# A change to a kernel

A Trainium2 kernel in raw Bass. Each change is traced through the code before it is run; then its result is given, and at the end why.

## The inputs

From the reference program:

~~~python
kernel_name = 'mk_xattn_seq_d2_seqx_r4_e73dd4'
~~~

The reference program's inputs, by name, type and shape:

~~~text
x: float32 [64, 128, 320]
ctx_768: float32 [64, 128, 192]
L0_xattn_Wq: float32 [320, 320]
L0_xattn_Wk: float32 [192, 320]
L0_xattn_Wv: float32 [192, 320]
L0_xattn_Wq_ca: float32 [4, 320]
L0_xattn_Wk_ca: float32 [192, 320]
L0_xattn_Wv_ca: float32 [192, 320]
L0_xattn_Wout: float32 [320, 320]
L0_xattn_b_out: float32 [320]
L1_xattn_n1_g: float32 [320]
L1_xattn_n1_b: float32 [320]
L1_xattn_q1: float32 [320, 320]
L1_xattn_k1: float32 [320, 320]
L1_xattn_v1: float32 [320, 320]
L1_xattn_o1_w: float32 [320, 320]
L1_xattn_o1_b: float32 [320]
L1_xattn_n2_g: float32 [320]
L1_xattn_n2_b: float32 [320]
L1_xattn_q2: float32 [320, 320]
L1_xattn_k2: float32 [192, 320]
L1_xattn_v2: float32 [192, 320]
L1_xattn_o2_w: float32 [320, 320]
L1_xattn_o2_b: float32 [320]
L1_xattn_n3_g: float32 [320]
L1_xattn_n3_b: float32 [320]
L1_xattn_ff_w1: float32 [320, 2560]
L1_xattn_ff_b1: float32 [2560]
L1_xattn_ff_w2: float32 [1280, 320]
L1_xattn_ff_b2: float32 [320]
~~~

## The kernel

This version passes the check below. Parts that the changes do not touch are left out, as marked.

~~~python
import concourse.bass as bass
from concourse import mybir
from contextlib import ExitStack
B, S, H, C = 64, 128, 320, 192
G = 2
STEPS = B // G
GS = G * S
T4 = 4
KEYS0 = S - T4
HEADS0, HEADS1 = 8, 20
D0, D1 = H // HEADS0, H // HEADS1
FF = 4 * H
FFT = FF // 128
EPS = 1e-5
J_BANKS = 4
CH0 = (120, 120, 80)
CH1 = (128, 128, 64)
# ... lines 18 to 28 stand in the diff
W_EXP = 14
WAIT_BASE = 48
# ... lines 31 to 36 stand in the diff
ATT_UNITS = (UNITS0, UNITS0, UNITS1, UNITS1)
KEYS = (S, KEYS0, S, S)
ALL_UNITS = [(att, b, u) for att in range(4) for b in range(G) for u in range(len(ATT_UNITS[att]))]
UNITS_STEP = len(ALL_UNITS)
STREAMS = ((0, 12), (12, 22), (22, 32))
# ... lines 42 to 44 left out
    att, b, u = ALL_UNITS[n]
# ... lines 46 to 48 left out
def stream_jobs(first, end, pre=None, mid=None, post=None):
    jobs = []
# ... lines 51 to 57 left out
def fft(t):
    return (f"ff{t}", 1, "AV")
def one(name, who):
    return (name, 1, who)
PRE1 = {4: [one("vca", "V")], 5: [one("XT2_1", "AV")], 7: [one("caT0", "V")], 10: [one("caT1", "V")], 11: [("Q2ca", 3, "A")],
# ... lines 63 to 79 stand in the diff
TAIL = [one("XT2_1", "AV")] + [fft(t) for t in range(FFT)] + [one("y0", "V"), one("y1", "V")]
class Jobs:
    def __init__(self, table, whole=None):
# ... lines 83 to 85 left out
        at = dict(self.skipped)
        self.at, self.mode, self.by_number = {}, {}, []
# ... lines 88 to 104 left out
    def take(self, jobs, name, k=0):
        assert jobs.number(name, k, self.who) == self.next, (self.who, name, k, self.next)
        self.next += 1
LOOP_JOBS = Jobs(BODY)
# ... lines 109 to 115 stand in the diff
        if k < 0:
            return None
        m, nums = HEAD_JOBS.by_number[k]
        back = 0
    elif n >= J_BANKS:
        m, nums = jobs.by_number[n - J_BANKS]
        back = 0
    else:
        at = max(k for k in range(PER["J"]) if k % J_BANKS == n % J_BANKS)
        m, nums = LOOP_JOBS.by_number[at]
        back = 1
    who = "V" if "V" in m else "A"
    return back, who, nums[who]
def build(nc, d, out):
    dt = mybir.dt
    f32, f16 = dt.float32, dt.float16
    ALU, ACT, AX = mybir.AluOpType, mybir.ActivationFunctionType, mybir.AxisListType
    ctx, staging = ExitStack(), ExitStack()
    with ctx:
        def sb(name, shape, dtype=f32):
            return ctx.enter_context(nc.sbuf_tensor(name, shape, dtype))
# ... lines 137 to 143 stand in the diff
        w_ff2 = sb("w_ff2", [128, FFT, H])
        w_qca = sb("w_qca", [T4, H])
        w16 = {n: sb("w16_" + n, [128, 2, 3, 2 * FF if n == "ff_w1" else H], f16) for n in MATSN}
        ident = sb("ident", [128, 128])
        mask0 = sb("mask0", [120, 3])
        mask1 = sb("mask1", [128, 8])
        mask_self = sb("mask_self", [128, 8])
# ... lines 151 to 157 stand in the diff
        v_b = sb("v_b", [1, H])
        one_row = sb("one_row", [1, S])
        one_col = sb("one_col", [128, 1])
        eps = sb("eps", [128, 1])
        minus_half = sb("minus_half", [128, 1])
        waited = sb("waited", [128, 1])
# ... lines 164 to 170 stand in the diff
        VX = sb("VX", [128, G, HEADS0, 2, D0 + 1], f16)
        V1 = sb("V1", [128, G, HEADS1, 2, D1 + 1], f16)
        V2 = sb("V2", [128, G, HEADS1, 2, D1 + 1], f16)
        X3 = sb("X3", [128, G, H])
        hT3 = sb("hT3", [128, 5, GS], f16)
        raw = {n: staging.enter_context(nc.sbuf_tensor("raw_" + n, [128, 3, 2 * FF if n == "ff_w1" else H], f32))
               for n in MATSN}
        staging.close()
        xT = sb("xT", [120, 3, GS])
        cT = sb("cT", [96, 2, GS])
        caG = sb("caG", [T4, GS])
        xin = sb("xin", [128, G, H])
        HS = xin
        carep = sb("carep", [96, 2, G, HEADS0, T4])
        QA, QB = sb("QA", [128, 3, GS]), sb("QB", [128, 3, GS])
        KA, KB = sb("KA", [128, 3, GS]), sb("KB", [128, 3, GS])
# ... lines 187 to 190 left out
        rden = sb("rden", [128, HEADS1])
        O = sb("O", [128, G, 3 * S])
        XH = O
        xrest = sb("xrest", [128, G, H])
        hT = sb("hT", [128, 3, GS])
        hTn = sb("hTn", [128, 5, GS], f16)
        kca = sb("kca", [120, 3, G, 3, T4])
        vca = sb("vca", [64, H])
# ... lines 199 to 208 stand in the diff
        m4 = sb("m4", [128, G * HEADS0])
        p4T = sb("p4T", [64, 128])
        X = sb("X", [128, G, H])
        stats = sb("stats", [128, G, 6])
# ... lines 213 to 215 left out
        F = sb("F", [128, FFT, GS])
# ... lines 217 to 219 left out
        raw_loaded = {n: sem("raw_loaded_" + n) for n in MATSN}
# ... lines 221 to 226 left out
        j_full = sem("j_full")
        a_done = sem("a_done")
        v_done = sem("v_done")
        s_full, s_max, s_exp = sem("s_full"), sem("s_max"), sem("s_exp")
        o_full, o_done = sem("o_full"), sem("o_done")
# ... lines 232 to 234 left out
        ext_ready, diag_ready, factor_ready = sem("ext_ready"), sem("diag_ready"), sem("factor_ready")
        dve_done, pool_done = sem("dve_done"), sem("pool_done")
# ... lines 237 to 244 stand in the diff
        for t, n in ((w_qca, "Wq_ca"), (mask0, "mask0"), (mask1, "mask1"), (maskv, "maskv"), (bias, "bias"),
                     (ff_b, "ff_b")):
            src = d[n]
# ... lines 248 to 252 left out
        def _(sp):
            def load_step(i):
                for k, r in enumerate(CH0):
                    sp.dma_start(xT[0:r, k, :], d["xT"][i, AT0[k]:AT0[k] + r, :]).then_inc(step_loaded, 16)
# ... lines 257 to 260 left out
            def load_next(i):
                sp.wait_ge(v_done, done(i, LOOP_JOBS.number("K2T2", 0, "V"), "V"))
                load_step(i + 1)
            for dst, n in ((ident[:, :], "ident"), (ln_b[:, :, :], "ln_b"), (ln_g[:, :, :], "ln_g")):
                sp.dma_start(dst, d[n]).then_inc(stored, 16)
# ... lines 266 to 286 left out
            def link(i, ins):
                links[0] += 1
                ins.then_inc(pool_done, 1)
                ahead = isinstance(i, int)
                pool.wait_ge(pool_done, links[0] if ahead else i * POOL_LINKS + POOL_HEAD_LINKS + links[0])
# ... lines 292 to 368 left out
        def _(act):
            order = Order("A")
            def bank_of(i, jobs, name, k=0):
                order.take(jobs, name, k)
                n = jobs.number(name, k)
                act.wait_ge(j_full, done(i, n, "J"))
                return j_bank[n % J_BANKS]
            def copy_chunk(i, jobs, name, k, dst, rows, shift=None):
                bank = bank_of(i, jobs, name, 0 if name[-1].isdigit() else k)
                r = rows[k]
                if shift is None:
                    nc.scalar.activation(dst[0:r, k, :], bank[0:r, 0:GS], ACT.Copy).then_inc(a_done, 1)
                else:
                    nc.scalar.activation(dst[0:r, k, :], bank[0:r, 0:GS], ACT.Identity,
                                         bias=qk_b[0:r, shift + k:shift + k + 1]).then_inc(a_done, 1)
            def copy_chunks(i, jobs, name, dst, rows, shift=None):
                for k in range(3):
                    copy_chunk(i, jobs, name, k, dst, rows, shift)
            def first_part(i, name, b, dst, heads, e, f):
# ... lines 388 to 398 stand in the diff
                    act.wait_ge(v_done, done(i, jobs.number(f"ff{t - 2}", 0, "V"), "V"))
                nc.scalar.activation(gate[:, t % 2, :], bank[:, 0:GS], ACT.Gelu, scale=scale[:, 1:2],
                                     bias=ff_b[:, FFT + t:FFT + t + 1]).then_inc(a_done, 1)
            def stream(i, first, end, pre, post):
                for x in range(first, end + 3):
                    for step in pre.get(x, ()):
                        step()
                    if first + 2 <= x < end + 2:
                        n = x - 2
                        att, _, u = ALL_UNITS[n]
                        m, keys = ATT_UNITS[att][u][2], KEYS[att]
                        bank = bank_of(i, LOOP_JOBS, f"T{n}")
                        nc.scalar.activation(PT[0:keys, n % 2, 0, 0:m * S], bank[0:keys, 0:m * S], ACT.Copy,
                                             scale=P_SCALE).then_inc(a_done, 1)
                    if x < end:
                        att, _, u = ALL_UNITS[x]
                        m, keys = ATT_UNITS[att][u][2], KEYS[att]
                        act.wait_ge(s_max, i * UNITS_STEP + x + 1)
                        for h in range(m):
                            last = nc.scalar.activation(
                                P[:, x % 3, h * keys:(h + 1) * keys], s_bank[x % 3][:, h * keys:(h + 1) * keys],
                                ACT.Exp, bias=nmax[:, x % 3, h:h + 1])
                        last.then_inc(s_exp, 1)
                    for step in post.get(x, ()):
                        step()
# ... lines 424 to 429 left out
            nc.scalar.activation(primed[:, :], eps[:, :], ACT.Copy).then_inc(a_done, HEAD_JOBS.skipped["A"])
            act.wait_ge(scale_ready, 1)
            for n in MATSN:
                for k in range(3):
                    nc.scalar.activation(w16[n][:, 0, k, :], raw[n][:, k, :], ACT.Copy,
                                         scale=gains[:, NORM_OF[n], k:k + 1]).then_inc(high_ready, 1)
# ... lines 436 to 439 left out
            with act.Fori(0, STEPS) as i:
# ... lines 441 to 443 left out
                stream(i, *STREAMS[0], {
                    5: [lambda: high_blocks(i, "XT2_1", hT3, 1)],
                    11: [lambda: copy_chunks(i, L, "Q2ca", QB, CH0)],
                    12: [lambda: exp4(i)],
                    14: [lambda: gelu(i, L, 1)]}, {
# ... lines 449 to 455 stand in the diff
                high_blocks(i, "XT0_1", hTn, 1)
                gelu(i, L, 9)
                load_exp_table()
# ... lines 459 to 473 stand in the diff
            order.restart()
            high_blocks(STEPS, "XT2_1", hT3, 1, TAIL_JOBS)
# ... lines 476 to 478 left out
        def _(dve):
            order = Order("V")
            links = [0]
            def link(i, ins):
                links[0] += 1
                ins.then_inc(dve_done, 1)
                ahead = isinstance(i, int) and i < 0
                dve.wait_ge(dve_done, links[0] if ahead else HEAD_LINKS + i * STEP_LINKS + links[0])
            def bank_of(i, jobs, name, k=0):
                order.take(jobs, name, k)
                n = jobs.number(name, k)
                if jobs.mode[name] == "AV":
                    dve.wait_ge(a_done, done(i, jobs.number(name, k, "A"), "A"))
                else:
                    dve.wait_ge(j_full, done(i, n, "J"))
                return j_bank[n % J_BANKS]
            def copy_chunk(i, jobs, name, k, dst, rows, shifted=False):
                bank = bank_of(i, jobs, name, 0 if name[-1].isdigit() else k)
                r = rows[k]
                if shifted:
                    nc.vector.tensor_scalar(dst[0:r, k, :], bank[0:r, 0:GS], qk_b[0:r, k:k + 1], None,
                                            ALU.add).then_inc(v_done, 1)
                else:
                    nc.vector.tensor_copy(dst[0:r, k, :], bank[0:r, 0:GS]).then_inc(v_done, 1)
# ... lines 503 to 505 left out
            def low_part(i, name, b, dst, heads, e, f):
                bank = bank_of(i, LOOP_JOBS, f"{name}_{b}")
                nc.vector.scalar_tensor_tensor(
                    out=dst[:, b, :, 1, 0:e], in0=bank[:, 0:H].rearrange("p (h e) -> p h e", h=heads),
                    scalar=factor[:, f:f + 1], in1=dst[:, b, :, 0, 0:e], op0=ALU.mult, op1=ALU.subtract)\
                    .then_inc(v_done, 1)
# ... lines 512 to 514 left out
            def extremes(rows, c, src, axis):
                nc.vector.tensor_reduce(ext_wide[0:rows, c:c + 1], src, axis=axis, op=ALU.max)
                return nc.vector.tensor_reduce(ext_wide[0:rows, c + 1:c + 2], src, axis=axis, op=ALU.min, negate=True)
# ... lines 518 to 520 left out
            def extremes_context(i):
                link(i - 1, extremes(96, 2, cT[:, :, :], AX.XY))
                nc.vector.tensor_copy(ext_wide[0:96, 4:6], ext_wide[0:96, 2:4]).then_inc(ext_ready, 1)
            def diagonal(i, jobs):
# ... lines 525 to 539 stand in the diff
                link(i, nc.vector.tensor_scalar(bits, bits, 0x7F800000, None, ALU.bitwise_and))
                link(i, nc.vector.tensor_scalar(bits, bits, -1, 254 << 23, ALU.mult, ALU.add))
                nc.vector.tensor_scalar(factor[:, :], factor[:, :], 2.0 ** V_EXP, None, ALU.mult)\
                    .then_inc(factor_ready, 1)
            def copy_hT(i, name, b, rows):
                bank = bank_of(i, LOOP_JOBS, name)
                nc.vector.tensor_copy(hT[0:rows[0], 0:2, b * S:(b + 1) * S],
# ... lines 547 to 561 stand in the diff
                if att == FIRST:
                    dve.wait_ge(xb_ready, i * (4 * G) + b + 1)
                dve.wait_ge(o_full, i * (4 * G) + att * G + b + 1)
                o = o_bank[:, 0:heads * (e + 1)].rearrange("p (h e) -> p h e", h=heads)
                link(i, nc.vector.reciprocal(rden[:, 0:heads].unsqueeze(2), o[:, :, e:e + 1]))
                nc.vector.tensor_tensor(dst[:, b, 0:H].rearrange("p (h e) -> p h e", h=heads), o[:, :, 0:e],
                                        rden[:, 0:heads].unsqueeze(2).to_broadcast([128, heads, e]), ALU.mult)\
                    .then_inc(o_done, 1)
            def stream(i, first, end, pre, mid, post):
                for x in range(first, end + 3):
                    for step in pre.get(x, ()):
                        step()
                    if x < end:
                        att, _, u = ALL_UNITS[x]
                        m, keys = ATT_UNITS[att][u][2], KEYS[att]
                        dve.wait_ge(s_full, i * UNITS_STEP + x + 1)
                        nc.vector.tensor_reduce(nmax[:, x % 3, 0:m],
                                                s_bank[x % 3][:, 0:m * keys].rearrange("p (h s) -> p h s", h=m),
                                                axis=AX.X, op=ALU.max, negate=True).then_inc(s_max, 1)
                    for step in mid.get(x, ()):
                        step()
                    if first + 2 <= x < end + 2:
                        n = x - 2
                        att, _, u = ALL_UNITS[n]
                        m, keys = ATT_UNITS[att][u][2], KEYS[att]
                        bank = bank_of(i, LOOP_JOBS, f"T{n}")
                        nc.vector.scalar_tensor_tensor(
                            out=PT[0:keys, n % 2, 1, 0:m * S], in0=bank[0:keys, 0:m * S], scalar=P_SCALE,
                            in1=PT[0:keys, n % 2, 0, 0:m * S], op0=ALU.mult, op1=ALU.subtract).then_inc(v_done, 1)
                    for step in post.get(x, ()):
                        step()
                    if x >= first + 3:
                        att, b, u = ALL_UNITS[x - 3]
                        if u == len(ATT_UNITS[att]) - 1:
                            normalise(i, att, b)
            def residual(i, j, b):
                name = f"outM{j}_{b}"
                bank = bank_of(i, LOOP_JOBS, name)
                dst = X3 if j == 2 else X
# ... lines 601 to 607 stand in the diff
                nc.vector.bn_aggr(mv[:, b, :], stats[:, b, :]).then_inc(var_ready, 1)
            def norm(i, j, b):
                src = X3 if j == 2 else X
# ... lines 611 to 613 left out
                nc.vector.tensor_scalar(XH[:, b, H:3 * S], src[:, b, 2 * S:H], mv[:, b, 0:1], rstd[:, b, :],
                                        ALU.subtract, ALU.mult).then_inc(xh_ready, 1)
            def ff(i, jobs, t):
                bank = bank_of(i, jobs, f"ff{t}")
                nc.vector.scalar_tensor_tensor(out=F[:, t, :], in0=bank[:, GS:2 * GS], scalar=ff_b[:, t:t + 1],
                                               in1=gate[:, t % 2, :], op0=ALU.add, op1=ALU.mult).then_inc(v_done, 1)
            def result(i, jobs, b, biases):
                bank = bank_of(i, jobs, f"y{b}")
                dve.wait_ge(xb_ready, i * (4 * G) + biases + b + 1)
                nc.vector.scalar_tensor_tensor(out=X3[:, b, :], in0=bank[:, 0:H], scalar=scale[:, 1:2],
                                               in1=X3[:, b, :], op0=ALU.mult, op1=ALU.add).then_inc(v_done, 1)
            def repeat_tokens(i):
                dve.wait_ge(step_loaded, i * LOADS_STEP + LOADS_STEP)
                for k in range(2):
                    last = nc.vector.tensor_copy(
# ... lines 629 to 721 left out
            nc.vector.tensor_copy(waited[:, :], eps[:, :]).then_inc(v_done, HEAD_JOBS.skipped["V"])
            nc.vector.memset(XH[:, :, :], 0.0).then_inc(xh_ready, 1)
            order.restart(HEAD_JOBS.skipped["V"])
# ... lines 725 to 730 stand in the diff
            diagonal(-1, HEAD_JOBS)
# ... lines 732 to 736 left out
            with dve.Fori(0, STEPS) as i:
# ... lines 738 to 741 left out
                stream(i, *STREAMS[0], {
# ... lines 743 to 749 left out
                    6: [lambda: ones_column(V0, HEADS0, D0, factor[:, F0:F0 + 1]),
# ... lines 751 to 756 stand in the diff
                for b in range(G):
                    bank = bank_of(i, L, "hs2", b)
# ... lines 759 to 765 stand in the diff
                for b in range(G):
# ... lines 767 to 771 left out
                low_blocks(i, "XT0_1", hTn, 1)
                ff(i, L, 9)
                copy_chunks(i, L, "K1T", KA, CH1, True)
# ... lines 775 to 781 stand in the diff
                         lambda: low_part(i, "V2", 0, V2, HEADS1, D1, F2)]})
                norm(i, 1, 0)
# ... lines 784 to 790 stand in the diff
                norm(i, 1, 1)
                extremes_x(i + 1)
                low_blocks(i, "XT1_1", hTn, 1)
                extremes_context(i + 1)
                result(i, L, 1, G)
# ... lines 796 to 806 stand in the diff
                norm(i, 2, 1)
                assert order.next == PER["V"]
                assert links[0] == STEP_LINKS, links[0]
# ... lines 810 to 816 left out
        def _(pe):
            filled = [0]
            def mm(o, lhsT, rhs, start=True, stop=True):
                return nc.tensor.matmul(o, lhsT, rhs, start=start, stop=stop)
            def j_next(i, jobs, name, k=0):
                n = jobs.number(name, k)
                assert n == filled[0], name
                filled[0] += 1
                before = last_on_bank(jobs, n)
                if before is not None:
                    back, who, number = before
                    pe.wait_ge(v_done if who == "V" else a_done, done(i - back, number, who))
                return j_bank[n % J_BANKS]
# ... lines 830 to 844 left out
            def natural(bank, wn, rows_k, src, b):
                for k, rk in enumerate(rows_k):
                    last = mm(bank[:, 0:H], src[0:rk, k, b * S:(b + 1) * S], w[wn][0:rk, k, :],
                              k == 0, k == len(rows_k) - 1)
                return last
            def turn(i, name, src, b, at, rows, jobs=LOOP_JOBS):
                bank = j_next(i, jobs, name)
                for k, r in enumerate(rows):
                    last = nc.tensor.transpose(bank[0:r, k * S:(k + 1) * S], src[:, b, at[k]:at[k] + r], ident[:, :])
                last.then_inc(j_full, 1)
# ... lines 855 to 888 left out
            def stream(i, first, end, pre, mid, post, queries):
                for x in range(first, end + 3):
# ... lines 891 to 920 left out
                    if x >= first + 3:
# ... lines 922 to 925 left out
                        V, e, hc = ((VX, D0, HC0), (V0, D0, HC0), (V1, D1, HC1), (V2, D1, HC1))[att]
                        if u == 0:
# ... lines 928 to 931 left out
                            if att * G + b:
                                pe.wait_ge(o_done, i * (4 * G) + att * G + b)
                        v_job_done(i, LOOP_JOBS, f"T{n}")
                        for h in range(m):
                            head = sum(hc[:c]) + h0 + h
                            for y, (pp, vp) in enumerate(PV_PASSES):
                                last = mm(o_bank[:, head * (e + 1):(head + 1) * (e + 1)],
                                          PT[0:keys, n % 2, pp, h * S:(h + 1) * S], V[0:keys, b, head, vp, :],
                                          y == 0, y == len(PV_PASSES) - 1)
                        if u == len(ATT_UNITS[att]) - 1:
                            last.then_inc(o_full, 1)
            def queries_ready(i, name):
                def wait(c):
                    n = LOOP_JOBS.number(f"{name}{c}" if f"{name}{c}" in LOOP_JOBS.at else name,
# ... lines 946 to 958 stand in the diff
            def turn_norm(i, j, b):
                pe.wait_ge(xh_ready, i * (3 * G) + j * G + b + 2)
                turn(i, f"XT{j}_{b}", XH, b, AT1, (S, S, S))
            def ff(i, jobs, t):
# ... lines 963 to 966 left out
                transposed16(bank[:, GS:2 * GS], "ff_w1", hT3, t * 128, 128).then_inc(j_full, 1)
            def ff_products(bank, b, t0, t1):
                for t in range(t0, t1):
                    last = mm(bank[:, 0:H], F[:, t, b * S:(b + 1) * S], w_ff2[:, t, :], t == 0, t == FFT - 1)
                return last
            def ff_out(i, jobs, b):
# ... lines 973 to 975 left out
                ff_products(bank, b, 0, FFT).then_inc(j_full, 1)
            def extremes_turned(i, jobs):
                bank = j_next(i, jobs, "mT")
                pe.wait_ge(ext_ready, i + 2)
                nc.tensor.transpose(bank[:, 0:128], ext_wide[:, :], ident[:, :]).then_inc(j_full, 1)
# ... lines 981 to 987 stand in the diff
            def scores4(i):
                bank = j_next(i, LOOP_JOBS, "s4")
                queries_ready(i, "Q2ca")(2)
                for b in range(G):
                    for c, r in enumerate(CH0):
                        at = (b * HEADS0 + sum(HC0[:c])) * T4
                        last = mm(bank[:, at:at + HC0[c] * T4], QB[0:r, c, b * S:(b + 1) * S],
                                  kca[0:r, c, b, 0:HC0[c], :].rearrange("p h t -> p (h t)"))
                last.then_inc(j_full, 1)
# ... lines 997 to 1003 left out
            pe.wait_ge(raw_loaded["v1"], 16)
            for k, rk in enumerate(CH1):
                mm(j_bank[1][0:1, 0:H], ln_b[0:rk, 0, k:k + 1], raw["v1"][0:rk, k, :], k == 0, k == 2)
            pe.wait_ge(raw_loaded["ff_w1"], 16)
            def ff_shifts(t0, t1):
                for t in range(t0, t1):
                    for k, rk in enumerate(CH1):
                        last = mm(j_bank[0][:, 16 + t:17 + t], raw["ff_w1"][0:rk, k, t * 128:(t + 1) * 128],
# ... lines 1012 to 1014 left out
            nc.tensor.transpose(j_bank[2][0:1, 0:128], amax_one_each[:, 2:3], ident[:, :]).then_inc(amax_turned, 1)
            pe.wait_ge(amax_one, 1)
            mm(j_bank[3][:, 0:1], one_row[:, :], amax_row[:, :]).then_inc(amax_all, 1)
            ff_shifts(0, 2 * FFT).then_inc(shifts_ready, 1)
            nc.tensor.transpose(j_bank[2][0:1, 0:128], amax_one_each[:, 2:3], ident[:, :])\
                .then_inc(j_full, HEAD_JOBS.skipped["J"])
# ... lines 1021 to 1029 left out
            pe.wait_ge(a_done, PER["A"])
            pe.wait_ge(v_done, PER["V"])
            with pe.Fori(0, STEPS) as i:
                L = LOOP_JOBS
                filled[0] = 0
# ... lines 1035 to 1042 stand in the diff
                    2: [lambda: token_keys(i, L)]}, {
                    6: [lambda: values(i, "V0", 0, "Wv")],
# ... lines 1045 to 1049 left out
                nc.tensor.transpose(j_next(i, L, "p4T")[:, 0:128], p4_wide[:, :, :].rearrange("p q t -> p (q t)"),
                                    ident[:, :]).then_inc(j_full, 1)
                ff(i, L, 3)
                v_job_done(i, L, "p4T")
                for b in range(G):
                    rows = slice(b * HEADS0 * T4, (b + 1) * HEADS0 * T4)
                    mm(j_next(i, L, "hs2", b)[:, 0:H], p4T[rows, :], vca[rows, :]).then_inc(j_full, 1)
# ... lines 1057 to 1066 stand in the diff
                ff(i, L, 8)
                turn_norm(i, 0, 1)
# ... lines 1069 to 1071 left out
                for b in range(G):
                    bank = j_next(i, L, f"V1_{b}")
                    for x, (blk, part, rows) in enumerate(PASSES):
                        mm(bank[:, 0:H], hTn[:, blk, b * S:(b + 1) * S], w16["v1"][:, part, rows, :], x == 0, False)
# ... lines 1076 to 1092 stand in the diff
                turn_norm(i, 1, 1)
                j_next(i, L, "y1")
                ff_products(bank, 1, 7, FFT).then_inc(j_full, 1)
                v_job_done(i, L, "XT1_1")
                chunk16(i, "Q2T0", 0, "q2", hTn)
                extremes_turned(i, L)
                chunk16(i, "Q2T1", 1, "q2", hTn)
# ... lines 1100 to 1117 stand in the diff
            filled[0] = 0
            turn_last(STEPS, TAIL_JOBS)
# ... lines 1120 to 1123 left out
def kernel(**inputs):
# ... lines 1125 to 1130 left out
    arrays = {
        "x": x,
        "xT": x.transpose(0, 3, 1, 2).reshape(STEPS + 1, H, GS),
        "cT": c.transpose(0, 3, 1, 2).reshape(STEPS + 1, C, GS),
# ... lines 1135 to 1141 stand in the diff
    def chunked(v):
        out = np.zeros((128, 3), v.dtype)
        for k, r in enumerate(CH1):
            out[:r, k] = v[AT1[k]:AT1[k] + r]
# ... lines 1146 to 1152 stand in the diff
    arrays["mask0"] = (np.arange(120)[:, None] // D0 == np.arange(3)).astype(np.float32) * np.float32(D0 ** -0.5)
    arrays["mask1"] = (np.arange(128)[:, None] // D1 == np.arange(8)).astype(np.float32) * np.float32(D1 ** -0.5)
    arrays["maskv"] = (np.arange(64)[:, None] // T4 % HEADS0 == np.arange(H) // D0).astype(np.float32)
    nc = bacc.Bacc("TRN2", target_bir_lowering=False, num_devices=1)
    arrays = {n: np.ascontiguousarray(a) for n, a in arrays.items()}
# ... lines 1158 to 1163 left out
~~~

## The check

Each version is built for the chip and then run in the instruction-level simulator with its race detector on. The run must end, and the outputs must be finite and agree with the reference within bounds. A version can fail by a data race, a semaphore race, a deadlock, NaN or inf, wrong values, a read of memory that it has not written, or a refusal by the build. The simulator fills memory that was never written with NaN and refuses most reads of bytes that still belong to an earlier tile.

## Change 1, to the kernel above

~~~diff
--- before.py
+++ after.py
@@ -18,11 +18,10 @@
 CHC = (96, 96)
 AT0, AT1 = (0, 120, 240), (0, 128, 256)
 HC0, HC1 = (3, 3, 2), (8, 8, 4)
-MATS0 = ("Wq", "Wout")
-MATS1 = ("o1_w", "o2_w")
+MATS0 = ("Wq",)
 MATSC = ("Wk", "Wv", "Wk_ca", "Wv_ca", "k2", "v2")
-MATSN = ("q1", "k1", "v1", "q2", "ff_w1")
-NORM_OF = {"q1": 0, "k1": 0, "v1": 0, "q2": 1, "ff_w1": 2}
+MATSN = ("q1", "k1", "v1", "q2", "ff_w1", "Wout", "o1_w", "o2_w")
+NORM_OF = {"q1": 0, "k1": 0, "v1": 0, "q2": 1, "ff_w1": 2, "Wout": 3, "o1_w": 3, "o2_w": 3}
 PASSES = ((0, 0, 0), (0, 1, 0), (3, 0, 0), (1, 0, 1), (1, 1, 1), (4, 0, 1), (2, 0, 2), (2, 1, 2))
 P_SCALE = 16384.0
 X_SCALE = 1024.0
@@ -31,6 +30,7 @@
 PV_PASSES = ((0, 0), (0, 1), (1, 0))
 V_EXP = 14
 FX, F0, F2, F1 = range(4)
+OUT_COLUMN = (0, 2, 1)
 UNITS0 = ((0, 0, 3), (1, 0, 3), (2, 0, 2))
 UNITS1 = ((0, 0, 4), (0, 4, 4), (1, 0, 4), (1, 4, 4), (2, 0, 4))
 CA, FIRST, SELF, CROSS = range(4)
@@ -63,17 +63,17 @@
         12: [one("s4", "V")], 14: [fft(1)]}
 MID1 = {2: [one("kca", "V")]}
 POST1 = {6: [one("V0_0", "AV")], 9: [one("V0_1", "AV")], 12: [fft(0)]}
-WINDOW1 = [fft(2), one("p4T", "V"), fft(3), ("hs2", G, "V"), fft(4), one("outT0_0", "V"), one("outT0_1", "V"), fft(5),
+WINDOW1 = [fft(2), one("p4T", "V"), fft(3), ("hs2", G, "V"), fft(4), one("outT0_0", "AV"), one("outT0_1", "AV"), fft(5),
            one("outM0_0", "V"), one("outM0_1", "V"), fft(6), fft(7), one("XT0_0", "AV"), fft(8), one("XT0_1", "AV"),
            fft(9), ("K1T", 3, "V"), one("V1_0", "AV"), one("V1_1", "AV"), ("Q1T", 3, "A")]
-PRE2 = {22: [one("outT1_0", "V")], 23: [one("V2_1", "AV")], 24: [one("outM1_0", "V")]}
+PRE2 = {22: [one("outT1_0", "AV")], 23: [one("V2_1", "AV")], 24: [one("outM1_0", "V")]}
 POST2 = {20: [one("V2_0", "AV")]}
-WINDOW2 = [one("K2T0", "V"), one("K2T1", "V"), one("K2T2", "V"), one("outT1_1", "V"), one("y0", "V"),
+WINDOW2 = [one("K2T0", "V"), one("K2T1", "V"), one("K2T2", "V"), one("outT1_1", "AV"), one("y0", "V"),
            one("outM1_1", "V"), one("XT1_0", "AV"), one("XT1_1", "AV"), one("y1", "V"), one("Q2T0", "A"),
            one("mT", "V"), one("Q2T1", "A"), one("mB", "V"), one("Q2T2", "A")]
-PRE3 = {32: [one("outT2_0", "V"), one("K0T1", "V")], 33: [one("Q0T0", "A")], 34: [one("outM2_0", "V")]}
+PRE3 = {32: [one("outT2_0", "AV"), one("K0T1", "V")], 33: [one("Q0T0", "A")], 34: [one("outM2_0", "V")]}
 POST3 = {30: [one("K0T0", "V")]}
-WINDOW3 = [("q1ca", 3, "A"), one("Q0T1", "A"), one("outT2_1", "V"), one("K0T2", "V"), one("outM2_1", "V"),
+WINDOW3 = [("q1ca", 3, "A"), one("Q0T1", "A"), one("outT2_1", "AV"), one("K0T2", "V"), one("outM2_1", "V"),
            one("XT2_0", "AV"), one("Q0T2", "A")]
 BODY = (stream_jobs(*STREAMS[0], PRE1, MID1, POST1) + WINDOW1 + stream_jobs(*STREAMS[1], PRE2, None, POST2) + WINDOW2
         + stream_jobs(*STREAMS[2], PRE3, None, POST3) + WINDOW3)
@@ -109,7 +109,7 @@
 HEAD_JOBS = Jobs(START, BODY)
 TAIL_JOBS = Jobs(TAIL)
 PER = LOOP_JOBS.total
-HEAD_LINKS, STEP_LINKS = 18, 22
+HEAD_LINKS, STEP_LINKS = 19, 25
 def last_on_bank(jobs, n):
     if jobs is HEAD_JOBS:
         k = n - HEAD_JOBS.skipped["J"] - J_BANKS
@@ -137,7 +137,7 @@
         def sem(name):
             return ctx.enter_context(nc.semaphore(name))
         w = {}
-        for n in MATS0 + MATS1:
+        for n in MATS0:
             w[n] = sb("w_" + n, [128, 3, H])
         for n in MATSC:
             w[n] = sb("w_" + n, [96, 2, H])
@@ -151,7 +151,7 @@
         mask_cross = sb("mask_cross", [128, 8])
         maskv = sb("maskv", [64, H])
         bias = sb("bias", [128, 4, H])
-        ln_g = sb("ln_g", [128, 3, 3])
+        ln_g = sb("ln_g", [128, 4, 3])
         ln_b = sb("ln_b", [128, 3, 3])
         ff_b = sb("ff_b", [128, 2 * FFT])
         qk_b = sb("qk_b", [128, 9])
@@ -164,7 +164,7 @@
         primed = sb("primed", [128, 1])
         amax = sb("amax", [128, len(MATSN), 2, 3])
         amax_one_each = sb("amax_one_each", [128, 3])
-        gains = sb("gains", [128, 3, 3])
+        gains = sb("gains", [128, 4, 3])
         amax_row = sb("amax_row", [1, 1])
         scale = sb("scale", [128, 3])
         V0 = sb("V0", [128, G, HEADS0, 2, D0 + 1], f16)
@@ -199,10 +199,12 @@
         ext_wide = sb("ext_wide", [128, 128])
         ones_square = sb("ones_square", [128, 128])
         emax = sb("emax", [128, 1])
-        diag = sb("diag", [128, 12])
-        sizes = sb("sizes", [128, 6])
+        diag = sb("diag", [128, 14])
+        sizes = sb("sizes", [128, 7])
         bound_mul, bound_add = sb("bound_mul", [128, 4]), sb("bound_add", [128, 4])
         factor = sb("factor", [128, 4])
+        out_factor = sb("out_factor", [128, 3])
+        out_inverse = sb("out_inverse", [128, 3])
         one1 = sb("one1", [128, 1])
         p4_wide = sb("p4", [128, S // T4, T4])
         p4 = p4_wide[:, 0:G * HEADS0, :]
@@ -237,8 +239,8 @@
         def done(i, number, who):
             return (i + 1) * PER[who] + number + 1
         loads = []
-        for n in MATS0 + MATS1 + MATSC:
-            rows = CH0 if n in MATS0 else CH1 if n in MATS1 else CHC
+        for n in MATS0 + MATSC:
+            rows = CH0 if n in MATS0 else CHC
             for k, r in enumerate(rows):
                 loads.append((w[n][0:r, k, :], d[n][sum(rows[:k]):sum(rows[:k]) + r, :]))
         loads.append((w_ff2[:, :, :], d["ff_w2"].rearrange("(t p) n -> p t n", p=128)))
@@ -388,11 +390,14 @@
                 bank = bank_of(i, LOOP_JOBS, f"{name}_{b}")
                 nc.scalar.activation(dst[:, b, :, 0, 0:e], bank[:, 0:H].rearrange("p (h e) -> p h e", h=heads),
                                      ACT.Copy, scale=factor[:, f:f + 1]).then_inc(a_done, 1)
-            def high_blocks(i, name, dst, b, jobs=LOOP_JOBS):
+            def high_blocks(i, name, dst, b, jobs=LOOP_JOBS, scaled=X_SCALE):
                 bank = bank_of(i, jobs, name)
                 nc.scalar.activation(dst[:, 0:3, b * S:(b + 1) * S],
                                      bank[:, 0:3 * S].rearrange("p (k s) -> p k s", k=3), ACT.Copy,
-                                     scale=X_SCALE).then_inc(a_done, 1)
+                                     scale=scaled).then_inc(a_done, 1)
+            def high_out(i, j, b):
+                c = OUT_COLUMN[j]
+                high_blocks(i, f"outT{j}_{b}", hTn, b, scaled=out_factor[:, c:c + 1])
             def gelu(i, jobs, t):
                 bank = bank_of(i, jobs, f"ff{t}")
                 if t >= 2:
@@ -449,7 +454,11 @@
                     6: [lambda: first_part(i, "V0", 0, V0, HEADS0, D0, F0)],
                     9: [lambda: first_part(i, "V0", 1, V0, HEADS0, D0, F0)],
                     12: [lambda: gelu(i, L, 0)]})
-                for t in range(2, 8):
+                for t in range(2, 5):
+                    gelu(i, L, t)
+                for b in range(G):
+                    high_out(i, 0, b)
+                for t in range(5, 8):
                     gelu(i, L, t)
                 high_blocks(i, "XT0_0", hTn, 0)
                 gelu(i, L, 8)
@@ -459,15 +468,19 @@
                 for b in range(G):
                     first_part(i, "V1", b, V1, HEADS1, D1, F1)
                 copy_chunks(i, L, "Q1T", QB, CH1, 3)
-                stream(i, *STREAMS[1], {23: [lambda: first_part(i, "V2", 1, V2, HEADS1, D1, F2)]},
+                stream(i, *STREAMS[1], {22: [lambda: high_out(i, 1, 0)],
+                                        23: [lambda: first_part(i, "V2", 1, V2, HEADS1, D1, F2)]},
                        {20: [lambda: first_part(i, "V2", 0, V2, HEADS1, D1, F2)]})
+                high_out(i, 1, 1)
                 high_blocks(i, "XT1_0", hTn, 0)
                 high_blocks(i, "XT1_1", hTn, 1)
                 for c in range(3):
                     copy_chunk(i, L, f"Q2T{c}", c, QA, CH1, 6)
-                stream(i, *STREAMS[2], {33: [lambda: copy_chunk(i, L, "Q0T0", 0, QA, CH0)]}, {})
+                stream(i, *STREAMS[2], {32: [lambda: high_out(i, 2, 0)],
+                                        33: [lambda: copy_chunk(i, L, "Q0T0", 0, QA, CH0)]}, {})
                 copy_chunks(i, L, "q1ca", QB, CH0)
                 copy_chunk(i, L, "Q0T1", 1, QA, CH0)
+                high_out(i, 2, 1)
                 high_blocks(i, "XT2_0", hT3, 0)
                 copy_chunk(i, L, "Q0T2", 2, QA, CH0)
                 assert order.next == PER["A"]
@@ -525,15 +538,16 @@
                 bank = bank_of(i, jobs, "mT")
                 nc.vector.tensor_reduce(emax[:, :], bank[:, 0:128], axis=AX.X, op=ALU.max).then_inc(v_done, 1)
                 dve.wait_ge(v_done, done(i, jobs.number("mT", 0, "V"), "V"))
-                nc.vector.tensor_scalar(diag[:, :], ident[:, 0:12], emax[:, 0:1], None, ALU.mult)\
+                nc.vector.tensor_scalar(diag[:, :], ident[:, 0:14], emax[:, 0:1], None, ALU.mult)\
                     .then_inc(diag_ready, 1)
             def factors(i, jobs):
                 bank = bank_of(i, jobs, "mB")
-                pairs = bank[:, 0:12].rearrange("p (q t) -> p q t", t=2)
+                pairs = bank[:, 0:14].rearrange("p (q t) -> p q t", t=2)
                 nc.vector.tensor_reduce(sizes[:, :], pairs, axis=AX.X, op=ALU.max).then_inc(v_done, 1)
                 dve.wait_ge(v_done, done(i, jobs.number("mB", 0, "V"), "V"))
                 if jobs is HEAD_JOBS:
-                    link(i, nc.vector.tensor_scalar(bound_mul[:, F0:F2 + 1], sizes[:, 4:6], float(C), None, ALU.mult))
+                    link(i, nc.vector.tensor_tensor(sizes[:, 4:5], sizes[:, 4:5], sizes[:, 6:7], ALU.max))
+                    link(i, nc.vector.tensor_scalar(bound_mul[:, F0:F2 + 1], sizes[:, 4:6], 2.0 * C, None, ALU.mult))
                 bits = factor[:, :].bitcast(dt.int32)
                 link(i, nc.vector.tensor_tensor(factor[:, :], sizes[:, 0:4], bound_mul[:, :], ALU.mult))
                 link(i, nc.vector.tensor_tensor(factor[:, :], factor[:, :], bound_add[:, :], ALU.add))
@@ -547,15 +561,26 @@
                                       bank[0:rows[0], 0:2 * S].rearrange("p (k s) -> p k s", k=2))
                 nc.vector.tensor_copy(hT[0:rows[2], 2, b * S:(b + 1) * S],
                                       bank[0:rows[2], 2 * S:3 * S]).then_inc(v_done, 1)
-            def low_blocks(i, name, dst, b, jobs=LOOP_JOBS):
+            def low_blocks(i, name, dst, b, jobs=LOOP_JOBS, scaled=X_SCALE):
                 bank = bank_of(i, jobs, name)
                 s = slice(b * S, (b + 1) * S)
                 nc.vector.scalar_tensor_tensor(
-                    out=dst[:, 3:5, s], in0=bank[:, 0:2 * S].rearrange("p (k s) -> p k s", k=2), scalar=X_SCALE,
+                    out=dst[:, 3:5, s], in0=bank[:, 0:2 * S].rearrange("p (k s) -> p k s", k=2), scalar=scaled,
                     in1=dst[:, 0:2, s], op0=ALU.mult, op1=ALU.subtract)
                 nc.vector.scalar_tensor_tensor(
-                    out=dst[64:128, 2, s], in0=bank[64:128, 2 * S:3 * S], scalar=X_SCALE,
+                    out=dst[64:128, 2, s], in0=bank[64:128, 2 * S:3 * S],
+                    scalar=scaled if isinstance(scaled, float) else scaled[64:128, :],
                     in1=dst[64:128, 2, s], op0=ALU.mult, op1=ALU.subtract).then_inc(v_done, 1)
+            def low_out(i, j, b):
+                c = OUT_COLUMN[j]
+                low_blocks(i, f"outT{j}_{b}", hTn, b, scaled=out_factor[:, c:c + 1])
+            def output_factors(i):
+                nc.vector.tensor_copy(out_factor[:, 0:2], factor[:, F0:F2 + 1])
+                link(i, nc.vector.tensor_copy(out_factor[:, 2:3], one1[:, :]))
+                link(i, nc.vector.tensor_scalar(out_inverse[:, :].bitcast(dt.int32), out_factor[:, :].bitcast(dt.int32),
+                                                -1, 254 << 23, ALU.mult, ALU.add))
+                link(i, nc.vector.tensor_scalar(out_inverse[:, :], out_inverse[:, :], scale[:, 1:2], X_SCALE,
+                                                ALU.mult, ALU.mult))
             def normalise(i, att, b):
                 heads, e = (HEADS0, D0) if att in (CA, FIRST) else (HEADS1, D1)
                 dst = HS if att == FIRST else O
@@ -601,7 +626,9 @@
                 dve.wait_ge(xb_ready, i * (4 * G) + (0, 2 * G, 3 * G)[j] + b + 1)
                 if j == 2 and b == 0:
                     dve.wait_ge(stored, i * (16 * G) + WAIT_BASE)
-                nc.vector.tensor_tensor(dst[:, b, :], bank[:, 0:H], X[:, b, :], ALU.add).then_inc(v_done, 1)
+                c = OUT_COLUMN[j]
+                nc.vector.scalar_tensor_tensor(out=dst[:, b, :], in0=bank[:, 0:H], scalar=out_inverse[:, c:c + 1],
+                                               in1=X[:, b, :], op0=ALU.mult, op1=ALU.add).then_inc(v_done, 1)
                 dve.wait_ge(v_done, done(i, LOOP_JOBS.number(name, 0, "V"), "V"))
                 link(i, nc.vector.bn_stats(stats[:, b, :], dst[:, b, :]))
                 nc.vector.tensor_copy(waited[:, :], eps[:, :])
@@ -725,6 +752,7 @@
             extremes(1, 6, v_b[:, :], AX.X)
             extremes(96, 8, w["Wv"][:, :, :], AX.XY)
             extremes(96, 10, w["v2"][:, :, :], AX.XY)
+            extremes(96, 12, w["Wv_ca"][:, :, :], AX.XY)
             copy_chunks(-1, HEAD_JOBS, "K0T", KA, CH0)
             extremes_x(0)
             extremes_context(0)
@@ -751,6 +779,7 @@
                         lambda: low_part(i, "V0", 0, V0, HEADS0, D0, F0)],
                     9: [lambda: low_part(i, "V0", 1, V0, HEADS0, D0, F0)],
                     12: [lambda: ff(i, L, 0)]})
+                output_factors(i)
                 ff(i, L, 2)
                 nc.vector.tensor_copy(p4T[:, :], bank_of(i, L, "p4T")[0:64, 0:128]).then_inc(v_done, 1)
                 ff(i, L, 3)
@@ -759,7 +788,7 @@
                     nc.vector.tensor_tensor(HS[:, b, :], bank[:, 0:H], HS[:, b, :], ALU.add).then_inc(v_done, 1)
                 ff(i, L, 4)
                 for b in range(G):
-                    copy_hT(i, f"outT0_{b}", b, CH0)
+                    low_out(i, 0, b)
                 ff(i, L, 5)
                 for b in range(G):
                     residual(i, 0, b)
@@ -775,7 +804,7 @@
                 for b in range(G):
                     low_part(i, "V1", b, V1, HEADS1, D1, F1)
                 stream(i, *STREAMS[1], {
-                    22: [lambda: copy_hT(i, "outT1_0", 0, CH1)],
+                    22: [lambda: low_out(i, 1, 0)],
                     23: [lambda: low_part(i, "V2", 1, V2, HEADS1, D1, F2)],
                     24: [lambda: residual(i, 1, 0)]}, {}, {
                     20: [lambda: ones_column(V2, HEADS1, D1, factor[:, F2:F2 + 1]),
@@ -784,7 +813,7 @@
                 copy_chunk(i, L, "K2T0", 0, KB, CH1)
                 copy_chunk(i, L, "K2T1", 1, KB, CH1)
                 copy_chunk(i, L, "K2T2", 2, KB, CH1)
-                copy_hT(i, "outT1_1", 1, CH1)
+                low_out(i, 1, 1)
                 result(i, L, 0, G)
                 residual(i, 1, 1)
                 low_blocks(i, "XT1_0", hTn, 0)
@@ -796,11 +825,11 @@
                 diagonal(i, L)
                 factors(i, L)
                 stream(i, *STREAMS[2], {
-                    32: [lambda: copy_hT(i, "outT2_0", 0, CH1), lambda: copy_chunk(i, L, "K0T1", 1, KA, CH0)],
+                    32: [lambda: low_out(i, 2, 0), lambda: copy_chunk(i, L, "K0T1", 1, KA, CH0)],
                     34: [lambda: residual(i, 2, 0)]}, {}, {
                     30: [lambda: copy_chunk(i, L, "K0T0", 0, KA, CH0)]})
                 norm(i, 2, 0)
-                copy_hT(i, "outT2_1", 1, CH1)
+                low_out(i, 2, 1)
                 copy_chunk(i, L, "K0T2", 2, KA, CH0)
                 residual(i, 2, 1)
                 low_blocks(i, "XT2_0", hT3, 0)
@@ -946,13 +975,25 @@
                                          0 if f"{name}{c}" in LOOP_JOBS.at else c, "A")
                     pe.wait_ge(a_done, done(i, n, "A"))
                 return wait
-            def turn_O(i, name, att, b, at, rows):
+            def turn_ca(i, b):
+                pe.wait_ge(o_done, i * (4 * G) + b + 1)
+                turn(i, f"caT{b}", O, b, AT0, CH0)
+            def turn_out(i, j, b, src):
+                bank = j_next(i, LOOP_JOBS, f"outT{j}_{b}")
+                for k in range(2):
+                    nc.tensor.transpose(bank[:, k * S:(k + 1) * S], src[:, b, k * S:(k + 1) * S], ident[:, :])
+                nc.tensor.transpose(bank[:, 2 * S:3 * S], src[:, b, 2 * S:H].unsqueeze(1).to_broadcast([128, 2, 64]),
+                                    ident[:, :]).then_inc(j_full, 1)
+            def turn_O(i, j, att, b):
                 pe.wait_ge(o_done, i * (4 * G) + att * G + b + 1)
-                turn(i, name, O, b, at, rows)
-            def out_proj(i, j, b, wn, rows):
+                turn_out(i, j, b, O)
+            def out_proj(i, j, b, wn):
                 bank = j_next(i, LOOP_JOBS, f"outM{j}_{b}")
                 v_job_done(i, LOOP_JOBS, f"outT{j}_{b}")
-                natural(bank, wn, rows, hT, b).then_inc(j_full, 1)
+                for x, (blk, part, rows) in enumerate(PASSES):
+                    last = mm(bank[:, 0:H], hTn[:, blk, b * S:(b + 1) * S], w16[wn][:, part, rows, :],
+                              x == 0, x == len(PASSES) - 1)
+                last.then_inc(j_full, 1)
             def turn_last(i, jobs):
                 pe.wait_ge(xh_ready, i * (3 * G) + 1)
                 turn(i, "XT2_1", XH, 1, AT1, (S, S, S), jobs)
@@ -981,7 +1022,7 @@
             def extremes_everywhere(i, jobs):
                 bank = j_next(i, jobs, "mB")
                 pe.wait_ge(diag_ready, i + 2)
-                mm(bank[:, 0:12], ones_square[:, :], diag[:, :]).then_inc(j_full, 1)
+                mm(bank[:, 0:14], ones_square[:, :], diag[:, :]).then_inc(j_full, 1)
             def queries2_ca(i):
                 v_job_done(i, LOOP_JOBS, "caT1")
                 chunks(i, LOOP_JOBS, "Q2ca", "Wq", CH0, hT, AT0, CH0)
@@ -1035,8 +1076,8 @@
                 stream(i, *STREAMS[0], {
                     4: [lambda: token_values(i, L)],
                     5: [lambda: turn_last(i, L)],
-                    7: [lambda: turn_O(i, "caT0", CA, 0, AT0, CH0)],
-                    10: [lambda: turn_O(i, "caT1", CA, 1, AT0, CH0)],
+                    7: [lambda: turn_ca(i, 0)],
+                    10: [lambda: turn_ca(i, 1)],
                     11: [lambda: queries2_ca(i)],
                     12: [lambda: scores4(i)],
                     14: [lambda: ff(i, L, 1)]}, {
@@ -1057,10 +1098,10 @@
                 ff(i, L, 4)
                 for b in range(G):
                     v_job_done(i, L, "hs2", b)
-                    turn(i, f"outT0_{b}", HS, b, AT0, CH0)
+                    turn_out(i, 0, b, HS)
                 ff(i, L, 5)
                 for b in range(G):
-                    out_proj(i, 0, b, "Wout", CH0)
+                    out_proj(i, 0, b, "Wout")
                 ff(i, L, 6)
                 ff(i, L, 7)
                 turn_norm(i, 0, 0)
@@ -1076,17 +1117,17 @@
                     mm(bank[:, 0:H], one_row[:, :], v_b[:, :], False, True).then_inc(j_full, 1)
                 chunks16(i, "Q1T", "q1", hTn)
                 stream(i, *STREAMS[1], {
-                    22: [lambda: turn_O(i, "outT1_0", SELF, 0, AT1, CH1)],
+                    22: [lambda: turn_O(i, 1, SELF, 0)],
                     23: [lambda: values(i, "V2", 1, "v2")],
-                    24: [lambda: out_proj(i, 1, 0, "o1_w", CH1)]}, {}, {
+                    24: [lambda: out_proj(i, 1, 0, "o1_w")]}, {}, {
                     20: [lambda: values(i, "V2", 0, "v2")]},
                     {SELF: queries_ready(i, "Q1T")})
                 chunk(i, L, "K2T0", 0, "k2", CHC, cT, AT1, CH1)
                 chunk(i, L, "K2T1", 1, "k2", CHC, cT, AT1, CH1)
                 chunk(i, L, "K2T2", 2, "k2", CHC, cT, AT1, CH1)
-                turn_O(i, "outT1_1", SELF, 1, AT1, CH1)
+                turn_O(i, 1, SELF, 1)
                 ff_out(i, L, 0)
-                out_proj(i, 1, 1, "o1_w", CH1)
+                out_proj(i, 1, 1, "o1_w")
                 turn_norm(i, 1, 0)
                 bank = j_ahead(i, L, "y1", 1)
                 ff_products(bank, 1, 0, 7)
@@ -1100,18 +1141,18 @@
                 extremes_everywhere(i, L)
                 chunk16(i, "Q2T2", 2, "q2", hTn)
                 stream(i, *STREAMS[2], {
-                    32: [lambda: turn_O(i, "outT2_0", CROSS, 0, AT1, CH1),
+                    32: [lambda: turn_O(i, 2, CROSS, 0),
                          lambda: chunk(i, L, "K0T1", 1, "Wk", CHC, cT, AT0, CH0)],
                     33: [lambda: chunk(i, L, "Q0T0", 0, "Wq", CH0, xT, AT0, CH0)],
-                    34: [lambda: out_proj(i, 2, 0, "o2_w", CH1)]}, {}, {
+                    34: [lambda: out_proj(i, 2, 0, "o2_w")]}, {}, {
                     30: [lambda: pe.wait_ge(step_loaded, i * LOADS_STEP + 2 * LOADS_STEP),
                          lambda: chunk(i, L, "K0T0", 0, "Wk", CHC, cT, AT0, CH0)]},
                     {CROSS: queries_ready(i, "Q2T")})
                 queries_ca(i, L)
                 chunk(i, L, "Q0T1", 1, "Wq", CH0, xT, AT0, CH0)
-                turn_O(i, "outT2_1", CROSS, 1, AT1, CH1)
+                turn_O(i, 2, CROSS, 1)
                 chunk(i, L, "K0T2", 2, "Wk", CHC, cT, AT0, CH0)
-                out_proj(i, 2, 1, "o2_w", CH1)
+                out_proj(i, 2, 1, "o2_w")
                 turn_norm(i, 2, 0)
                 chunk(i, L, "Q0T2", 2, "Wq", CH0, xT, AT0, CH0)
                 assert filled[0] == PER["J"]
@@ -1135,7 +1176,7 @@
     }
     channels = np.linspace(0, C - 1, S).astype(np.int64)
     arrays["caG"] = c[:, :, KEYS0:, :][:, :, :, channels].transpose(0, 2, 1, 3).reshape(STEPS + 1, T4, GS)
-    for n in MATS0 + MATS1 + MATSC + ("ff_w2", "Wq_ca"):
+    for n in MATS0 + MATSC + ("ff_w2", "Wq_ca"):
         arrays[n] = p[n]
     for n in MATSN:
         arrays[n] = np.concatenate([p[n], p[n][AT1[2]:]])
@@ -1146,7 +1187,7 @@
         out[64:, 2] = v[AT1[2]:]
         return out
     arrays["bias"] = np.broadcast_to(np.stack([p[n] for n in ("b_out", "o1_b", "o2_b", "ff_b2")]), (128, 4, H))
-    arrays["ln_g"] = np.stack([chunked(p[f"n{j}_g"]) for j in (1, 2, 3)], 1)
+    arrays["ln_g"] = np.stack([chunked(p[f"n{j}_g"]) for j in (1, 2, 3)] + [np.ones((128, 3), np.float32)], 1)
     arrays["ln_b"] = np.stack([chunked(p[f"n{j}_b"]) for j in (1, 2, 3)], 1)
     arrays["ff_b"] = p["ff_b1"].reshape(2 * FFT, 128).T
     arrays["ident"] = np.eye(128, dtype=np.float32)
~~~

### Trace

1. Hunks in order.
- Tables: `Wout`, `o1_w`, `o2_w` move from `MATS0`/`MATS1` to `MATSN`, with `NORM_OF` 3. `OUT_COLUMN` is new.
- Job table: all six `outT` jobs go from "V" to "AV".
- Links: `HEAD_LINKS` 18→19, `STEP_LINKS` 22→25.
- SBUF: `ln_g`, `gains` [128,4,3]; `diag` 14; `sizes` 7; new `out_factor`, `out_inverse` [128,3].
- `loads` drops three matrices.
- ACT: `high_blocks` takes `scaled`; `high_out` is added at five places (six calls).
- DVE: `diag`/`mB` widths become 14. One head `tensor_tensor` is new, the bound becomes 2C, and `low_blocks` takes `scaled`. `low_out` and `output_factors` are new, `residual` becomes a scaled add, and extremes columns 12:14 are new.
- PE: `turn_ca`, `turn_out`, `turn_O`; `out_proj` in f16 passes over `hTn` and `w16`; 14 columns in `mB`.
- Host: `ln_g` gets a fourth plane of ones.

2. Space. Persistent: three `w_` matrices leave, 3·(3·320·4) = 11520 B. Three `w16` arrive, 3·(2·3·320·2) = 11520 B. Small tensors grow by under 100 B. Staging: raw was 4·3840 + 30720 = 46080 B and is now 57600 B. The tensors placed after `staging.close()` sum, from printed shapes, to more than 50000 B before the unprinted `P` and `PT`. The peak therefore moves little. The total cannot be formed.

3. Does the longer raw region (bytes 46080 to 57600) now lie under something written early in the head? Tensors near `ext_wide` and `F` fall there. `XH` (= `O`) already lay over older raw bytes, and its head memset follows the left-out preparation, so a wait for raw readers must exist for it. The preparation lines are left out; they also decide whether `gains` covers four planes and whether count waits follow `len(MATSN)`. This remains a residual risk, not a finding.

4. Link counts. Head: the one new `link` in `factors` under `HEAD_JOBS` gives 19. Step: `output_factors` has three `link` calls (copy of `one1`, bit inverse, scaling), so 22+3 = 25. `residual` keeps its link on `bn_stats`. Both constants agree.

5. Job order on ACT. Window 1 table: ff2, ff3, ff4, outT0_0, outT0_1, ff5, ff6, ff7, XT0_0. ACT code: gelu 2,3,4, `high_out` 0 and 1, gelu 5,6,7, XT0_0. They match. Stream 1 has pre 22 outT1_0, then T20, pre 23 V2_1, and after it outT1_1, XT1_0, XT1_1. These match too. Stream 2: pre 32 outT2_0, T30, 33 Q0T0; window: q1ca ×3, Q0T1, outT2_1, XT2_0, Q0T2. ACT agrees with it. DVE call sites stay where `copy_hT` stood, so V numbers hold. J numbers do not change.

6. Can the new ACT dependence close a cycle? For outT0_0, PE needs V hs2, and V passes hs2 after ff3. ACT has issued gelu 3 before; gelu 4 needs V ff2. Then `high_out` needs only the PE transpose, and `low_out` needs `high_out`. gelu 5 needs V ff3, already past. At x=32, `turn_O` needs normalise of CROSS b=0. Its last unit is 26, so it ran at x=29. outT2_1 needs unit 31, normalised at x=34, before the PE window call is required. ACT reaches it after q1ca and Q0T1, neither of which waits on outT2_1. No cycle.

7. Bank reuse. `who = "V" if "V" in m` makes PE wait on the V reader, which in AV mode waited on `a_done`. Both readers are covered, and ACT and DVE do not touch the bank together.

8. `hTn` reuse. Does ACT overwrite halves that PE still reads? `high_out(i,0,b)` waits `j_full` of the transpose, issued after the previous outM2_1. The Trainium skill's TensorE page says MATMULs complete in program order. XT0_0 is turned after both outM0 products; outT1_0 after V1 and Q1T; XT1_0 after outM1_1; outT2_0 after Q2T2. outT1_1 touches only b=1 while outM1_0 read b=0. DVE's low half: `out_proj` waits `v_job_done(outT…)`, so the next ACT write at that b also follows DVE. Closed.

9. `out_factor` and ACT. Written by DVE before ff2. ACT reads it after outT0's `j_full`, which PE gates on V hs2, a later DVE job; the links confirm completion. The next rewrite, in step i+1, follows `low_out(i,2,1)`, which waited on ACT's last read. The first copy has no increment of its own, but the linked copy follows it in the same DVE stream. `factor` itself was last written with `factor_ready`. `low_part` V0 earlier in the step waits `a_done` of ACT's scaled copy; ACT's own wait is left out, but ACT reads the same value there.

10. Column meaning. `factor[:, F0:F2+1]` is columns 1,2, that is F0,F2. `OUT_COLUMN` gives j=0→F0, j=2→F2, j=1→`one1`. V1 comes from scaled `hTn` times scaled `w16`, so F1 is not its true factor. Whether `one1` is the true power of two sits in left-out lines; its name and `ones_column` use fit.

11. Inverse: bits·(−1)+254·2^23 inverts a power of two; all terms are multiples of 2^23, exact in fp32. The product with `scale[:,1:2]` and 1024: `gelu` uses `scale[:,1]` to undo 1024 times the weight scale, so times 1024 leaves the weight scale alone. `out_factor`·O·wscale·inverse gives O·W. Correct.

12. f16 range. HS holds the first attention plus p4·vca; the bound 2C·max(Wv, Wv_ca)·cmax covers both. With V_EXP 14 the value stays under 65504.

13. The duplicated third chunk. `turn_out` sends columns 256:320 twice, giving 128 partitions; rows 64:128 become the low part by `low_blocks`. `w16` from the host concatenation has the same rows doubled. PASSES (2,0,2),(2,1,2) then match. `src[:, b, 2*S:H]` is in bounds for `HS` (320) and `O` (384), and stale columns 320:384 of `O` are not read.

14. Is `.unsqueeze(1).to_broadcast([128,2,64])` legal as a transpose input? Dim 0 steps one row, later steps are 0 and 1, count 128. By the skill's SBUF page, an operand is step/count pairs with partitions from dim 0. The output is 128 fp32 columns at byte 1024 of a 2 KiB bank. Whether the builder compares ranks is not printed.

15. Scalars. `scaled[64:128, :]` starts at partition 64, as do in1 and out. The float case stays a float because `X_SCALE = 1024.0`. The `residual` has one PSUM tensor input.

16. Extremes: columns 12:14 from `Wv_ca` (96 rows), `ident[:,0:14]`, `bank[:,0:14]`, `sizes` 7: widths agree. `Wv_ca` is loaded before `v2` in `loads`; the wait is left out, so its coverage is not shown.

17. Weighing: no printed line fails. The riskiest new access is ACT's `hTn` write in `high_out`, closed by `bank_of`'s `j_full` wait after in-order PE reads. Residual risks are the staging overlay, the rank-3 transpose and the hidden preparation. Expected: a pass.

Verdict before the run: it passes the check (chance of passing: 75 in 100).

### Result

The version was refused by the build.

~~~text
AssertionError: matmul: the stationary operand (lhsT) lowers to [[640, 128], [0, 2], [1, 64]], which must be a [K, M] pattern with exactly one free dimension (got 3 dims including the partition dim); slice or rearrange lhsT so its free dims merge (the compiler back end: "RHS AP can only have one free dimension")
  line 1202, in kernel: build(nc, d, out)
  line 845, in build: @block.tensor
  line 1101, in _: turn_out(i, 0, b, HS)
  line 985, in turn_out: nc.tensor.transpose(bank[:, 2 * S:3 * S], src[:, b, 2 * S:H].unsqueeze(1).to_broadcast([128, 2, 64]),
~~~

## Trying a fix

Step 14 of the trace raised this operand and left open whether the builder takes it. `src[:, b, 2 * S:H].unsqueeze(1).to_broadcast([128, 2, 64])` is the stationary operand, and its free pairs `[0, 2]` and `[1, 64]` cannot merge into the one free dimension that is allowed. `640` is the row of `HS`. A repair must still put columns 256:320 on partitions 0:64 and again on 64:128.

~~~diff
--- before.py
+++ after.py
@@ -983,6 +983,6 @@
                 for k in range(2):
                     nc.tensor.transpose(bank[:, k * S:(k + 1) * S], src[:, b, k * S:(k + 1) * S], ident[:, :])
-                nc.tensor.transpose(bank[:, 2 * S:3 * S], src[:, b, 2 * S:H].unsqueeze(1).to_broadcast([128, 2, 64]),
-                                    ident[:, :]).then_inc(j_full, 1)
+                nc.tensor.transpose(bank[:, 2 * S:3 * S], src[:, b, H - S:H], ident[:, :])
+                nc.tensor.transpose(bank[0:64, 2 * S:3 * S], src[:, b, 2 * S:H], ident[:, :]).then_inc(j_full, 1)
             def turn_O(i, j, att, b):
                 pe.wait_ge(o_done, i * (4 * G) + att * G + b + 1)
~~~

Both operands are now plain column runs. The first transpose takes columns 192:320, so 256:320 land on partitions 64:128; the second overwrites partitions 0:64 with 256:320. TensorE finishes them in program order, and only the second raises `j_full`, so job and link counts and space stay as they were. New is an overwrite of unread PSUM by the same engine. The larger risk is a second fault in the staging overlay or in left-out preparation lines. Chance of passing: 73 in 100.

The patched version failed with a data race.

~~~text
RaceCondition: Single-core race (core 0)
WRITE(raw_o2_w) without proper synchronization with prior op WRITE(ones_square) which is DVE instruction #12, but this WRITE is only synchronized with DVE instructions through #0. The current op is SDMA packets on HWDGE queue of SP (qSPDynamicHW) engines 0,1,2,3,4,5,6,7,8,9,10,11,12,13,14,15 (#10 on engine 0).
Prior Instruction I-1046 : DVE Memset out=[dt.float32@ones_square_set:[[128, 128], [1, 128]]] mode=Const constant=1065353216 
Current Instruction I-62 :  SP DMACopy out=[dt.float32@raw_o2_w_set:[[960, 128], [320, 3], [1, 320]]] in=[dt.float32@in_o2_w_set:[[320, 128], [40960, 3], [1, 320]]] queue=qSPDynamicHW mode=Copy oob_is_err=True cce_op=AluOpType.bypass single_packet=False ant_dge_precooked=True  update:S[raw_loaded_o2_w]+=16
~~~

### A second try, on top of the first

The first fault is gone; another that it hid now shows. The DMA into `raw_o2_w` is unordered with the DVE memset of `ones_square`, the prior write. Change 1 added three matrices of 3840 B to `MATSN`, so the raw tensors grew from 46080 to 57600 B. `staging.close()` hands those bytes to later tensors, and `raw_o2_w`, allocated last, takes bytes 53760 to 57600. `ones_square`, 512 B long, overlaps it and so starts above 53248, beyond the old end. Step 3 left this open. One repair is to keep early-written tensors past 57600. `F` holds 10 * 256 * 4 = 10240 B and is written by `ff` in the loop. Placed before `ext_wide`, it lifts `ones_square` above 63488 and `ext_wide` above 62976, with the small tensors after them, which are likely set early too.

~~~diff
--- before.py
+++ after.py
@@ -197,4 +197,5 @@
         kca = sb("kca", [120, 3, G, 3, T4])
         vca = sb("vca", [64, H])
+        F = sb("F", [128, FFT, GS])
         ext_wide = sb("ext_wide", [128, 128])
         ones_square = sb("ones_square", [128, 128])
@@ -216,5 +217,4 @@
         rstd = sb("rstd", [128, G, 1])
         gate = sb("gate", [128, 2, GS])
-        F = sb("F", [128, FFT, GS])
         banks = [ctx.enter_context(nc.psum_tensor(f"bank{i}", [128, 512], f32)) for i in range(8)]
         s_bank, o_bank, j_bank = banks[0:3], banks[3], banks[4:8]
~~~

Only the order of allocation changes, so the total and the staging peak should stay the same. `ones_square` and all that follows it clear the raw tensors. `F` lies over their end instead, but its first writer is `ff`, after the preparation. What remains includes `vca`, `kca` and `hTn`, which may meet the longer region, and waits in left-out lines that might count too few matrices. These likely hold, since the counts seem to follow `MATSN`. Chance of passing: 70 in 100.

The patched version passed the check.

The run confirms both patches together; the patched version was not run on a chip. They cure both faults, and no part of the change is given up: the doubled chunk takes one more transpose, which overwrites partitions 0:64 of what the transpose before it wrote, and `F` only moves. Neither patch was shown to pass alone. That the small tensors are set early and that waits follow `MATSN` were guesses at left-out lines. `hTn`, `kca` and `vca` may still lie over the longer raw region. That their first writes are ordered there rests on the run, not on printed lines.

## Why change 1 failed

The first rule comes from the build: the stationary operand is a [K, M] pattern with exactly one free dimension. A transpose makes the data `lhsT`. Before the change, `turn` passed plain slices.

The second rule is about space. Bytes freed by `staging.close()` serve both a raw tensor and a later one, so the first write to the later tensor must be ordered after the DMA into the raw one and after the last read of it, or the later tensor must lie past the raw region. Nothing ordered the early memset of `ones_square` against that DMA. Before the change the raw region ended below `ones_square`, and its place protected it.

On a chip. The build refuses this version, so no program exists and nothing reaches a chip.

The trace in hindsight. Step 14 went wrong. It asked about the right operand but treated it by the general form: "an operand is step/count pairs with partitions from dim 0". It then closed on "Whether the builder compares ranks is not printed". What counts is how many free dimensions the stationary operand keeps after merging, not whether two ranks agree.

The Trainium skill's TensorE page gives `out = in.T @ identity` and defines `lhsT` as the stationary side. The printed code also flattens `p4_wide` with `rearrange("p q t -> p (q t)")` before transposing it.

Step 13 took the doubled chunk as delivered ("sends columns 256:320 twice") before its operand was shown legal. Step 17's "no printed line fails" was false: the printed last call of `turn_out` fails.

Step 3 asked the question behind the second fault and placed `ext_wide` near the longer region. It then let the ordering of `XH` stand for its neighbours and closed on "a residual risk, not a finding". A wait that orders one late memset does not order an earlier one. Step 3 also named `F` as near that region. With `gate` in front of it, as the second patch prints, `F` began above 59000 and so past 57600; only the patch moved it over the raw end.

Step 2 has two false counts. The small tensors grow by 132 B, not under 100 B, because `amax` follows `len(MATSN)` and alone adds 3·2·3·4 = 72 B. The shapes after `staging.close()` that were printed before the trace sum to 49540 B, not to more than 50000 B; `gate`, whose shape only the second patch prints, adds 2048 B. Neither decided the result: the placement of early-written tensors failed, not the total.

To carry over. When a change makes a broadcast or multi-dimensional view the stationary operand of a matmul, or the data of a TensorE transpose, which is also `lhsT`, write out its step and count pairs, and check that all free dimensions merge into one. A step of 0 with a count above 1 in front of a unit-step run of several elements does not merge; the patched version uses two plain slices instead. When a staging region grows, also list the tensors that now lie under its new end, and ask of each whether its first write is ordered after the loads into those bytes and after the last reads of what they loaded.
